# A change to a kernel

A Trainium2 kernel in raw Bass. Each change is traced through the code before it is run; then its result is given, and at the end why.

## The inputs

From the reference program:

~~~python
kernel_name = 'mk_pixart_resid_d2_seqx_r8_bb6ec2'
~~~

The reference program's inputs, by name, type and shape:

~~~text
x: float32 [32, 64, 128]
cond_1024: float32 [32, 128]
ctx_1024: float32 [32, 64, 128]
L0_xcond_W_attn: float32 [64, 256]
L0_xcond_b_attn: float32 [64]
L0_xcond_W_comb: float32 [128, 256]
L0_xcond_b_comb: float32 [128]
L0_xcond_W_ih: float32 [128, 128]
L0_xcond_b_ih: float32 [128]
L0_xcond_W_hh: float32 [128, 128]
L0_xcond_b_hh: float32 [128]
L0_xcond_W_out: float32 [128, 128]
L0_xcond_b_out: float32 [128]
L0_ffn_router_w: float32 [64, 128]
L0_ffn_e_bias: float32 [64]
L0_ffn_Wg: float32 [64, 128, 64]
L0_ffn_Wu: float32 [64, 128, 64]
L0_ffn_Wd: float32 [64, 64, 128]
L0_ffn_SWg: float32 [128, 128]
L0_ffn_SWu: float32 [128, 128]
L0_ffn_SWd: float32 [128, 128]
L1_xcond_attn1_wq: float32 [128, 1024]
L1_xcond_attn1_wk: float32 [128, 1024]
L1_xcond_attn1_wv: float32 [128, 1024]
L1_xcond_attn1_wo: float32 [1024, 128]
L1_xcond_attn1_bo: float32 [128]
L1_xcond_attn2_wq: float32 [128, 1024]
L1_xcond_attn2_wk: float32 [128, 1024]
L1_xcond_attn2_wv: float32 [128, 1024]
L1_xcond_attn2_wo: float32 [1024, 128]
L1_xcond_attn2_bo: float32 [128]
L1_xcond_ff_w1: float32 [128, 1024]
L1_xcond_ff_b1: float32 [1024]
L1_xcond_ff_w2: float32 [512, 128]
L1_xcond_ff_b2: float32 [128]
L1_xcond_norm1_w: float32 [128, 256]
L1_xcond_norm1_b: float32 [256]
L1_xcond_norm2_w: float32 [128, 256]
L1_xcond_norm2_b: float32 [256]
L1_xcond_norm3_w: float32 [128, 256]
L1_xcond_norm3_b: float32 [256]
L1_ffn_weight: float32 [128, 128]
L1_ffn_disha: float32 [64, 128]
~~~

## The kernel

This version passes the check below. Parts that the changes do not touch are left out, as marked.

~~~python
from contextlib import ExitStack
import concourse.bass as bass
from concourse import mybir
F32 = mybir.dt.float32
F16 = mybir.dt.float16
ALU = mybir.AluOpType
ACT = mybir.ActivationFunctionType
AX_X = mybir.AxisListType.X
P = 128
EPS = 1e-5
SPLIT = 4097.0
TAKEN = -3.0e38
IDLE_GAPS = 4
class Tally:
    def __init__(self, engine, sem, per):
        self.engine, self.sem, self.per = engine, sem, per
        self.base, self.n = 0, 0
    def round(self, k):
        assert self.n in (0, self.per), (self.n, self.per)
        self.base, self.n = k * self.per, 0
    def end(self):
        assert self.n == self.per, (self.n, self.per)
    def mark(self, ins):
        ins.then_inc(self.sem, 1)
        self.n += 1
    def settle(self, ins):
        self.mark(ins)
        self.engine.wait_ge(self.sem, self.base + self.n)
def build(nc, ins, out):
    B, T, D = ins["x"].shape
    L = ins["ctx_1024"].shape[1]
    E, _, I = ins["L0_ffn_Wg"].shape
    TL = P // B
    NT = T // TL
    CH = 4
    TPC = NT // CH
    SPC = T // CH
    CT = SPC * B
    PAIRS = E // 2
    NPAIR = B // 2
    G = 8
    GE = E // G
    TOPG = 4
    DH = 64
    H = ins["L1_xcond_attn1_wq"].shape[1] // DH
    HP = H // 2
# ... lines 47 to 49 left out
    with ctx:
        def sb(name, shape, dt=F32):
            return ctx.enter_context(nc.sbuf_tensor(name, shape, dt))
        def sem(name):
            return ctx.enter_context(nc.semaphore(name))
        ident = sb("ident", [P, P])
        ident16 = sb("ident16", [P, P], F16)
        ones_row = sb("ones_row", [1, P])
# ... lines 58 to 63 left out
        k_split, k_rsqrt, k_half, k_eps = (consts[:, i:i + 1] for i in range(4))
# ... lines 65 to 81 left out
        ctxT = sb("ctxT", [P, B * L])
        encC = sb("encC", [P, NPAIR, P])
        wg = sb("wg", [P, E, I])
        wu = sb("wu", [P, E, I])
        wd = sb("wd", [P, PAIRS, P])
# ... lines 87 to 94 stand in the diff
        b2_row = sb("b2_row", [1, P])
        norm_w = wo[0][:, 0:6, :].rearrange("p (n a) d -> p n (a d)", a=2)
        norm_b = sb("norm_b", [P, 6])
        ss = sb("ss", [P, 6, B])
        xtok = sb("xtok", [P, NT, P])
        xn = sb("xn", [P, NT, P])
        pick = xn[:, :, :].rearrange("p n d -> p (n d)").bitcast(F16).rearrange("p (n c) -> p n c", c=P)
# ... lines 102 to 107 stand in the diff
        (mean, var, den, rden, den_hi, den_lo) = (small[:, i, :] for i in range(6))
        ex = sb("ex", [P, 7, CT])
        raw_qk = wu[:, :, :].rearrange("p (a b) i -> p a (b i)", a=4)
# ... lines 111 to 114 left out
        rsum = sb("rsum", [B, 1])
# ... lines 116 to 128 left out
        stats = sb("stats", [P, TPC, 6])
        mv = sb("mv", [P, TPC, 2])
        rstd = sb("rstd", [P, TPC])
# ... lines 132 to 146 left out
        thcb = sb("thcb", [P, 2, 2, CT])
# ... lines 148 to 150 left out
        gu = ex[:, 3:5, :]
        hid = ex[:, 5:7, :]
        x2tok, a2tok = xn, cen
# ... lines 154 to 188 stand in the diff
        def bank(i):
            return ps[:, i, :]
        groups = []
# ... lines 192 to 210 left out
        N_RNN = len(groups)
# ... lines 212 to 216 left out
        for a in range(2):
            for g in range(4):
                heads = range(8 * (g // 2) + g % 2, 8 * (g // 2) + 8, 2)
# ... lines 220 to 226 stand in the diff
        N_SETUP = len(groups)
        def evacuated(eng, g):
            eng.wait_ge(s["setup_act"] if g % 2 else s["setup_dve"], g // 2 + 1)
        def width(items):
# ... lines 231 to 249 stand in the diff
            xv = ins["x"].rearrange("b (n t) d -> t b n d", t=TL)
            for tl in range(TL):
                sp.dma_start(xtok[tl * B:(tl + 1) * B, :, :], xv[tl]).then_inc(s["x_in"], 16)
            for a in range(2):
                sp.dma_start(ctx_tok[a * L:(a + 1) * L, :, :],
                             ins["ctx_1024"].rearrange("(j a) l d -> a l j d", a=2)[a]).then_inc(s["ctx_in"], 16)
# ... lines 256 to 261 stand in the diff
            evacuated(sp, N_SETUP - 1)
            evacuated(sp, N_SETUP - 2)
            sp.dma_start(wu[:, :, :], ins["L0_ffn_Wu"].rearrange("e h i -> h e i")).then_inc(s["moe_w_in"], 16)
            for a in range(2):
# ... lines 266 to 272 stand in the diff
                        sp.dma_start(wo[a][half * DH:(half + 1) * DH, t::2, :], view[half, t])\
                          .then_inc(s["att_w_in"], 16)
                sp.dma_start(bo_row[a][:, :], ins[f"L1_xcond_attn{a + 1}_bo"].unsqueeze(0)).then_inc(s["att_w_in"], 16)
            sp.dma_start(w1[:, :], ins["L1_xcond_ff_w1"]).then_inc(s["att_w_in"], 16)
            sp.dma_start(w2[:, :, :], ins["L1_xcond_ff_w2"].rearrange("(c p) n -> p c n", p=P)).then_inc(s["att_w_in"], 16)
            sp.dma_start(b1c[:, :], ins["L1_xcond_ff_b1"].rearrange("(c p) -> p c", p=P),
                         allow_slow_non_contiguous=True).then_inc(s["att_w_in"], 16)
            sp.dma_start(b2_row[:, :], ins["L1_xcond_ff_b2"].unsqueeze(0)).then_inc(s["att_w_in"], 16)
            outv = out.rearrange("b t d -> (b t) d").rearrange("(n p) d -> p n d", p=P)
            with sp.Fori(0, CH) as j:
# ... lines 283 to 289 stand in the diff
        @block.gpsimd
        def _(pool):
            chain = [0]
            def settle(ins_):
                chain[0] += 1
                ins_.then_inc(s["pool_chain"], 1)
                pool.wait_ge(s["pool_chain"], chain[0])
# ... lines 297 to 322 left out
            nc.gpsimd.memset(ones_row[:, :], 1.0).then_inc(s["consts_ready"], 2)
            pool.wait_ge(s["den0_ready"], 1)
            half_b = k_half.broadcast_to([P, NT])
            nc.gpsimd.tensor_tensor(den, var, half_b, ALU.pow).then_inc(s["den0_ready"], 1)
            def pool_chunk(k, c):
# ... lines 328 to 335 left out
                add, sub, mul = ALU.add, ALU.subtract, ALU.mult
# ... lines 337 to 344 left out
            pool.wait_ge(s["xn_ready"], 1)
# ... lines 346 to 350 left out
            pool.wait_ge(s["exact_ready"], CH * 17)
            pool.wait_ge(s["setup_ps"], N_RNN)
            settle(nc.gpsimd.memset(pick, 0.0))
            for half in range(2):
                view = pick[half * E:(half + 1) * E].rearrange("p n (a i) -> p n a i", a=2)
                nc.gpsimd.affine_select(out=view, in_=view, compare_op=ALU.not_equal, fill=1.0, base=0,
# ... lines 357 to 362 stand in the diff
                pool.wait_ge(s["stats_ready"], m + 1)
                t.settle(nc.gpsimd.tensor_tensor(rstd[:, :], mv[:, :, 1], k_eps.broadcast_to([P, TPC]), ALU.add))
                t.mark(nc.gpsimd.tensor_tensor(rstd[:, :], rstd[:, :], k_rsqrt.broadcast_to([P, TPC]), ALU.pow))
                for n in range(UNITS):
                    done = m * UNITS + n
                    pool.wait_ge(s["gu_ready"], done + 1)
                    if n < PAIRS:
                        pool.wait_ge(s["cb_ready"], m * PAIRS + n + 1)
                    if n >= 2:
                        pool.wait_ge(s["y_ready"], done - 1)
                    other = cbs[:, n % 2, :] if n < PAIRS else k_half.broadcast_to([P, CT])
                    nc.gpsimd.tensor_tensor(hid[:, n % 2, :], gu[:, n % 2, :], other, ALU.mult)\
                      .then_inc(s["hid_ready"], 1)
            stage(0)
# ... lines 377 to 396 stand in the diff
                for n in range(2):
                    pool.wait_ge(s["f_stats"], j * 2 + n + 1)
                    t.settle(nc.gpsimd.tensor_tensor(rstd[:, :], mv[:, :, 1], k_eps.broadcast_to([P, TPC]), ALU.add))
                    nc.gpsimd.tensor_tensor(rstd[:, :], rstd[:, :], k_rsqrt.broadcast_to([P, TPC]), ALU.pow)\
                      .then_inc(s["f_rstd"], 1)
        @block.scalar
        def _(act):
            for sbuf, name in ((raw_attn, "L0_xcond_W_attn"), (raw_comb, "L0_xcond_W_comb"), (raw_ih, "L0_xcond_W_ih"),
                               (raw_hh, "L0_xcond_W_hh"), (raw_out, "L0_xcond_W_out"), (raw_ffn, "L1_ffn_weight"),
                               (raw_cond, "cond_1024"), (raw_router, "L0_ffn_router_w")):
                act.dma_start(sbuf[:, :], ins[name]).then_inc(s["rnn_w_in"], 16)
            for t in range(2):
                act.dma_start(battn_row[:, t * L:(t + 1) * L], ins["L0_xcond_b_attn"].unsqueeze(0)).then_inc(s["rnn_w_in"], 16)
            act.dma_start(bout_row[:, :], ins["L0_xcond_b_out"].unsqueeze(0)).then_inc(s["rnn_w_in"], 16)
            act.dma_start(bcomb[:, :], ins["L0_xcond_b_comb"].unsqueeze(1)).then_inc(s["rnn_w_in"], 16)
            act.dma_start(b2col[:, 0:1], ins["L0_xcond_b_ih"].unsqueeze(1)).then_inc(s["rnn_w_in"], 16)
            act.dma_start(b2col[:, 1:2], ins["L0_xcond_b_hh"].unsqueeze(1)).then_inc(s["rnn_w_in"], 16)
            act.dma_start(ebias[:, :], ins["L0_ffn_e_bias"].partition_broadcast(P)).then_inc(s["rnn_w_in"], 16)
            for t in range(2):
                act.dma_start(dd[t * 64:(t + 1) * 64, :], ins["L1_ffn_disha"]).then_inc(s["norm_in"], 16)
            for n in range(3):
                act.dma_start(norm_w[:, n, :], ins[f"L1_xcond_norm{n + 1}_w"]).then_inc(s["norm_in"], 16)
            for n in range(3):
                act.dma_start(norm_b[:, 2 * n:2 * n + 2],
                              ins[f"L1_xcond_norm{n + 1}_b"].rearrange("(c p) -> p c", p=P),
                              allow_slow_non_contiguous=True).then_inc(s["norm_in"], 16)
            copy = nc.scalar.copy
# ... lines 424 to 430 stand in the diff
                                     accum_out=esum[:, :]).then_inc(s["exp_ready"], 1)
            def rnn_tanh(t, st):
                act.wait_ge(s["hn_ready"], t + 1)
                nc.scalar.activation(Hc[:, st, :], bank(7)[:, 64:64 + B], ACT.Tanh, bias=bh[:, :])\
                  .then_inc(s["h_ready"], 1)
            def xn_chunk(k):
                if not isinstance(k, int):
                    act.wait_ge(s["hn_ready"], k * SPC)
                nc.scalar.copy(xnc[:, :], xnT[:, bass.ds(k * CT, CT)]).then_inc(s["xnc_ready"], 1)
# ... lines 440 to 445 stand in the diff
                    act.wait_ge(s["router_ps"], m + 1)
                    nc.scalar.activation(ez[:, :, :], bank(0)[:, 0:TPC * E].rearrange("p (n e) -> p n e", e=E),
                                         ACT.Exp, scale=-1.0).then_inc(s["ez_ready"], 1)
                elif p == 6:
                    act.wait_ge(s["coefT_ps"], m + 1)
                    nc.scalar.copy(coefT[:, :], bank(4)[:, 0:256].bitcast(F16)).then_inc(s["coefT_ready"], 1)
            def unit(m, n):
                done = m * UNITS + n
                act.wait_ge(s["gu_ps"], done + 1)
                if n >= 2:
                    act.wait_ge(s["gu_ready"], done - 1)
                nc.scalar.activation(th[:, n % 2, :], bank(n % 2), ACT.Tanh, scale=0.5).then_inc(s["th_ready"], 1)
                if n < PAIRS:
                    act.wait_ge(s["cb_ps"], m * PAIRS + n + 1)
                    if n >= 2:
                        act.wait_ge(s["hid_ready"], done - 1)
                    nc.scalar.copy(cbs[:, n % 2, :], bank(4)).then_inc(s["cb_ready"], 1)
            def stage(k, m, recur):
                if recur:
                    xn_chunk(k)
                for gap in range(GAPS):
                    st, place = divmod(gap, IDLE_GAPS)
# ... lines 468 to 478 left out
            nc.scalar.copy(Hc[:, SPC - 1, :], condT).then_inc(s["h_ready"], 1)
            evacuated(act, N_RNN - 1)
            evacuated(act, N_RNN - 2)
            stage(0, None, True)
# ... lines 483 to 513 stand in the diff
                    nc.scalar.activation(th4[:, c, :], bank(4 + c), ACT.Gelu, bias=b1c[:, FC + c:FC + c + 1])\
                      .then_inc(s["f_gelu"], 1)
                act.wait_ge(s["f_nT2"], j + 1)
                nc.scalar.copy(xn2T[:, :], bank(5)).then_inc(s["f_n2"], 1)
        @block.vector
        def _(dve):
            V = nc.vector
            chain = [0]
            def settle(ins_):
                chain[0] += 1
                ins_.then_inc(s["dve_setup"], 1)
                dve.wait_ge(s["dve_setup"], chain[0])
            add, sub, mul = ALU.add, ALU.subtract, ALU.mult
# ... lines 527 to 550 left out
            V.tensor_scalar(small[:, 6, :], var, 1.0, None, mul).then_inc(s["den0_ready"], 1)
            dve.wait_ge(s["den0_ready"], 2)
# ... lines 553 to 574 left out
            settle(V.reciprocal(rden, den))
            V.tensor_tensor(xn[:, :, :], cen[:, :, :], rden.unsqueeze(2).broadcast_to([P, NT, P]), mul)\
# ... lines 577 to 584 stand in the diff
            settle(V.tensor_tensor(w_eff[:, :], w_T2[:, P:2 * P], dd[:, :], add))
            rt = Tally(dve, s["rnn_dve"], SPC)
            pt = Tally(dve, s["pro_dve"], 84)
            ut = Tally(dve, s["unit_dve"], UNITS)
            def rnn(t, place):
# ... lines 590 to 593 left out
                elif place == 1:
# ... lines 595 to 599 left out
                    V.tensor_tensor(eb[:, :], bank(7)[:, 0:B], ebmask[:, :], mul).then_inc(s["eb_ready"], 1)
# ... lines 601 to 604 left out
            def part(m, p):
                if p == 0:
                    dve.wait_ge(s["exact_ready"], (m + 1) * 17)
# ... lines 608 to 690 left out
            def unit(m, n):
                done = m * UNITS + n
                dve.wait_ge(s["th_ready"], done + 1)
                if n > 0:
                    dve.wait_ge(s["gu_ready"], done)
                ut.settle(V.scalar_tensor_tensor(ga[:, :], th[:, n % 2, :], 1.0, bank(n % 2), add, mul))
                if n >= 2:
                    dve.wait_ge(s["hid_ready"], done - 1)
                V.tensor_tensor(gu[:, n % 2, :], ga[:, :], bank(2 + n % 2), mul).then_inc(s["gu_ready"], 1)
            def stage(k, m, recur):
# ... lines 701 to 705 left out
                for gap in range(GAPS + 1):
                    st, place = divmod(gap, IDLE_GAPS)
# ... lines 708 to 714 left out
                if m is not None:
                    dve.wait_ge(s["gu_ready"], (m + 1) * UNITS)
                    dve.wait_ge(s["y_ready"], (m + 1) * UNITS)
                    dst = xT[:, :, bass.ds(m * SPC, SPC)].rearrange("p b t -> p t b")
                    dve.wait_ge(s["x1T_ready"], m + 1)
                    V.tensor_tensor(dst, dst, bank(5).rearrange("p (t b) -> p t b", b=B), add)\
                     .then_inc(s["x2_ready"], 1)
            stage(0, None, True)
            with dve.Fori(0, CH - 1) as m:
                stage(m + 1, m, True)
            stage(CH, CH - 1, False)
            evacuated(dve, n_norm)
# ... lines 727 to 781 stand in the diff
                a2 = a2tok[:, bass.ts(j, TPC), :]
                x2 = x2tok[:, bass.ts(j, TPC), :]
                def norm4(n, src):
                    for t in range(TPC):
                        ft.mark(V.bn_stats(stats[:, t, :], src[:, t, :]))
                    dve.wait_ge(s["f_dve"], ft.base + ft.n)
# ... lines 788 to 820 left out
        def _(pe):
            mm = nc.tensor.matmul
            need = {"rnn_w_in": 16 * 15, "ctx_in": 32, "xn_ready": 1, "qk_in": 64,
                    "norm_in": 16 * 8}
            def setup(g):
                what, items, dst, after = groups[g]
                if what != "none":
                    pe.wait_ge(s[what], need[what])
                if after is not None:
                    evacuated(pe, after)
                    evacuated(pe, after - 1)
                if g >= 8:
                    evacuated(pe, g - 8)
                for n, (col, item) in enumerate(items):
                    if item[0] == "t":
                        in_ = item[1]
                        k = in_.shape[0]
                        last = nc.tensor.transpose(bank(g % 8)[:, col:col + k], in_, ident[0:k, 0:k])
                    else:
                        last = mm(bank(g % 8)[:, col:col + item[2].shape[-1]], item[1], item[2], start=True, stop=True)
                last.then_inc(s["setup_ps"], 1)
# ... lines 842 to 903 left out
            def unit(m, n):
                done = m * UNITS + n
# ... lines 906 to 914 left out
                mm(bank(2 + n % 2), b, xn2T[:, :], start=True, stop=True).then_inc(s["gu_ps"], 1)
# ... lines 916 to 927 left out
            def stage(k, m, recur):
                kk[0] = k
                for gap in range(GAPS + 2):
                    st, place = divmod(gap, IDLE_GAPS)
# ... lines 932 to 940 left out
                if m is not None:
                    pe.wait_ge(s["x2_ready"], m + 1)
            stage(0, None, True)
            with pe.Fori(0, CH - 1) as m:
# ... lines 945 to 998 stand in the diff
                    last = nc.tensor.transpose(bank(0)[:, t * P:(t + 1) * P], xn2c[:, t, :], ident[:, :])
                last.then_inc(s["f_nT"], 1)
# ... lines 1001 to 1035 left out
~~~

## The check

Each version is built for the chip and then run in the instruction-level simulator with its race detector on. The run must end, and the outputs must be finite and agree with the reference within bounds. A version can fail by a data race, a semaphore race, a deadlock, NaN or inf, wrong values, a read of memory that it has not written, or a refusal by the build. The simulator fills memory that was never written with NaN and refuses most reads of bytes that still belong to an earlier tile.

## Change 1, to the kernel above

~~~diff
--- before.py
+++ after.py
@@ -87,8 +87,8 @@
         swg = sb("swg", [P, P])
         swu = sb("swu", [P, P])
         swd = sb("swd", [P, P])
-        M = [sb(f"M{a}", [P, H, P]) for a in range(2)]
-        wv = [sb(f"wv{a}", [P, H * DH]) for a in range(2)]
+        M = [sb(f"M{a}", [P, 2, H, P], F16) for a in range(2)]
+        wv = sb("wv", [P, 2, 2, H * DH], F16)
         wo = [sb(f"wo{a}", [P, HP, P]) for a in range(2)]
         bo_row = [sb(f"bo_row{a}", [1, P]) for a in range(2)]
         b1c = sb("b1c", [P, 2 * FC])
@@ -102,6 +102,7 @@
         cen = sb("cen", [P, NT, P])
         xnT = sb("xnT", [P, NT * P])
         xT = sb("xT", [P, B, T])
+        wv32 = xT[:, :, :].rearrange("p (a b) t -> p a (b t)", a=2)
         Hc = sb("Hc", [P, SPC, B])
         xnc = sb("xnc", [P, CT])
         small = sb("small", [P, 24, NT])
@@ -154,35 +155,42 @@
         wg_f, wu_f, wd_f = (w[:, :, :].rearrange("p a b -> p (a b)") for w in (wg, wu, wd))
         th4 = wd_f[:, 0:FC * CT].rearrange("p (c n) -> p c n", n=CT)
         hid4 = wd_f[:, FC * CT:].rearrange("p (c n) -> p c n", n=CT)
-        x2s = sb("x2s", [P, P])
-        ctxs = sb("ctxs", [P, P])
-        xin = sb("xin", [P, P])
-        r1 = sb("r1", [P, P])
-        nrm = sb("nrm", [P, P])
-        hT = sb("hT", [P, P])
-        ast = sb("ast", [P, 6])
-        amv = sb("amv", [P, 2])
-        arstd = sb("arstd", [P, 1])
-        Gs = wg_f[:, 0:2048].rearrange("p (b h q) -> p b h q", b=2, q=64)
-        Vbd = wg_f[:, 2048:4096].rearrange("p (b h d) -> p b h d", b=2, d=P)
-        Pm, Pn = (wu_f[:, i * 1024:(i + 1) * 1024].rearrange("p (b h k) -> p b h k", b=2, k=64) for i in range(2))
-        amax = sb("amax", [P, 2, HP])
-        asum = sb("asum", [P, 2, HP])
-        PT = wu_f[:, 2048:3072].rearrange("p (b r d) -> p b r d", b=2, d=P)
-        OT = wu_f[:, 3072:4096].rearrange("p (h b q) -> p h b q", b=2, q=64)
+        def stream(x, gv, pp, po):
+            g16 = gv[:, 0:2048].bitcast(F16).rearrange("p (x b h q) -> p x b h q", x=2, b=2, q=64)
+            t = {"G": g16, "V": gv[:, 2048:4096].rearrange("p (b h d) -> p b h d", b=2, d=P),
+                 "Pm": pp[:, 0:1024].rearrange("p (b h k) -> p b h k", b=2, k=64),
+                 "Pn": pp[:, 1024:2048].rearrange("p (b h k) -> p b h k", b=2, k=64),
+                 "PT": po[:, 0:1024].rearrange("p (b r d) -> p b r d", b=2, d=P),
+                 "OT": po[:, 1024:2048].rearrange("p (h b q) -> p h b q", b=2, q=64)}
+            few = thcb[:, 0 if x == "A" else 1, :, :].rearrange("p a b -> p (a b)")
+            for n, name in enumerate(("x2s", "ctx32", "xin", "r1", "nrm", "h32", "h", "c")):
+                t[name] = few[:, n * P:(n + 1) * P]
+            for name in ("h", "c"):
+                t[name] = t[name].bitcast(F16).rearrange("p (x d) -> p x d", x=2)
+            for name, n in (("st", 6), ("mv", 2), ("rstd", 1)):
+                t[name] = sb(f"{x}_{name}_sb", [P, n])
+            for name in ("amax", "asum"):
+                t[name] = sb(f"{x}_{name}_sb", [P, 2, HP])
+            t["small"] = 0 if x == "A" else 1
+            return t
+        enc_f = encC[:, :, :].rearrange("p j d -> p (j d)")
+        streams = {"A": stream("A", wg_f, wd_f[:, 0:2048], wd_f[:, 2048:4096]),
+                   "B": stream("B", wu_f, xnT, enc_f)}
         ps = ctx.enter_context(nc.psum_tensor("ps", [P, 8, 512], F32))
         s = {n: sem(n) for n in (
             "consts_ready", "waited_apart", "pick_ready", "x_in", "rnn_w_in", "ctx_in", "moe_w_in", "att_w_in", "qk_in", "norm_in", "out_stored",
-            "setup_ps", "setup_dve", "setup_act", "dve_setup", "den0_ready", "den_ready", "xn_ready", "pool_chain", "exact_ready",
+            "setup_ps", "setup_dve", "setup_act", "split_hi", "dve_setup", "den0_ready", "den_ready", "xn_ready", "pool_chain", "exact_ready",
             "xnc_ready", "logits_ready", "nmax_ready", "exp_ready", "diag_ready", "eT_ready", "eb_ready",
             "comb_ps_ready", "comb_ready", "hn_ready", "h_ready", "rnn_dve",
             "wout_ps", "flags_ready", "cnt_ready", "stats_ready", "rstd_ready", "norm_ready", "tr_ready",
             "x1T_ready", "xn2T_ready", "router_ps", "ez_ready", "coef_ready", "coefT_ps", "coefT_ready",
             "pro_dve", "gu_ps", "cb_ps", "th_ready", "cb_ready", "gu_ready", "hid_ready", "y_ready", "x2_ready",
             "unit_dve",
-            "a_slices", "a_x2T", "a_xin", "a_stats", "a_rstd", "a_norm", "a_nT", "a_hT", "a_Gps", "a_Gdve", "a_Gact",
-            "a_Vps", "a_V", "a_Sps", "a_sub", "a_exp", "a_rsum", "a_P", "a_PTps", "a_PT", "a_Ops", "a_O",
-            "a_Wps", "a_dve", "a_pool", "vbd_zero",
+            "att_done", "vbd_zero", "wv_in", "wv_split",
+            *(f"{x}_{y}" for x in "AB" for y in (
+                "slices", "ctx_split", "x2_ps", "stats", "rstd", "norm", "nT_ps", "h32", "h_hi", "h_lo", "G_ps", "G_hi", "G_lo",
+                "V_ps", "V_sb", "S_ps", "sub", "exp", "rsum", "P_ready", "PT_ps", "PT_sb", "O_ps", "O_dve", "O_act",
+                "W_ps", "dve", "pool")),
             "f_stats", "f_rstd", "f_norm", "f_nT", "f_hT", "f_up", "f_gelu", "f_hid", "f_down", "f_nT2", "f_n2", "f_last", "f_dve", "f_pool", "f_out")}
         def apart(eng):
             eng.sem_inc(s["waited_apart"], 1)
@@ -220,7 +228,7 @@
                 groups.append(("none", [((h % 8 // 2) * P, ("m", big[64 * (h % 2):64 * (h % 2) + 64, 2 * a, h // 2, :],
                                                        big[64 * (h % 2):64 * (h % 2) + 64, 2 * a + 1, h // 2, :]))
                                         for h in heads],
-                               M[a][:, heads[0]:heads[-1] + 1:2, :], N_RNN + 8 - 1))
+                               (M[a], heads[0]), N_RNN + 8 - 1))
         n_norm = len(groups)
         groups.append(("norm_in", [(j * B, ("m", norm_w[:, j // 2, (j % 2) * P:(j % 2 + 1) * P], condT))
                                    for j in range(6)], ss[:, :, :].rearrange("p a b -> p (a b)"), 2))
@@ -231,19 +239,37 @@
             last, what = items[-1]
             n = what[1].shape[0] if what[0] == "t" else what[2].shape[-1]
             return last + n
-        def evac(eng, copy, g, post=None):
+        def splits(g):
+            return isinstance(groups[g][2], tuple)
+        def evac_split(dve, g):
+            m, h0 = groups[g][2]
+            hi, lo = (m[:, x, h0:h0 + 7:2, :] for x in range(2))
+            src = bank(g % 8).rearrange("p (a b) -> p a b", b=P)
+            dve.wait_ge(s["setup_ps"], g + 1)
+            nc.vector.tensor_copy(hi, src).then_inc(s["split_hi"], 1)
+            dve.wait_ge(s["split_hi"], g - N_RNN - 7)
+            nc.vector.tensor_tensor(lo, src, hi, ALU.subtract)\
+              .then_inc(s["setup_act"] if g % 2 else s["setup_dve"], 1)
+        def evac(eng, copy, g):
             need, items, dst, _ = groups[g]
             eng.wait_ge(s["setup_ps"], g + 1)
-            src = bank(g % 8)[:, 0:width(items)]
-            if len(dst.shape) == 3:
-                src = src.rearrange("p (a b) -> p a b", b=P)
-            copy(dst, src).then_inc(s["setup_act"] if g % 2 else s["setup_dve"], 1)
+            copy(dst, bank(g % 8)[:, 0:width(items)]).then_inc(s["setup_act"] if g % 2 else s["setup_dve"], 1)
         GAPS = IDLE_GAPS * SPC
         PRO = {0: 0, 1: 1, 3: 2, 5: 3, 7: 4, 9: 5, 12: 6}
         UNITS = PAIRS + 1
         U0, U1 = 13, 60
         unit_gap = [U0 + (n * (U1 - U0)) // (UNITS - 1) for n in range(UNITS)]
         units_at = {g: [n for n in range(UNITS) if unit_gap[n] == g] for g in range(GAPS + 4)}
+        ROUNDS = NPAIR // 2
+        def turns(eng, half):
+            def body(i, before):
+                for a in range(2):
+                    half(("A", i, a), ("B", i, 0) if a else before)
+                    half(("B", i, a), ("A", i, a))
+            body(0, None)
+            with eng.Fori(0, ROUNDS - 1) as j:
+                body(j + 1, ("B", j, 1))
+            half(None, ("B", ROUNDS - 1, 1))
         block = ctx.enter_context(nc.Block())
         @block.sync
         def _(sp):
@@ -256,6 +282,8 @@
             for a in range(2):
                 for j, w in enumerate(("wq", "wk")):
                     sp.dma_start(raw_qk[:, 2 * a + j, :], ins[f"L1_xcond_attn{a + 1}_{w}"]).then_inc(s["qk_in"], 16)
+            for a in range(2):
+                sp.dma_start(wv32[:, a, :], ins[f"L1_xcond_attn{a + 1}_wv"]).then_inc(s["wv_in"], 16)
             sp.dma_start(wg[:, :, :], ins["L0_ffn_Wg"].rearrange("e h i -> h e i")).then_inc(s["moe_w_in"], 16)
             for sbuf, name in ((swg, "L0_ffn_SWg"), (swu, "L0_ffn_SWu"), (swd, "L0_ffn_SWd")):
                 sp.dma_start(sbuf[:, :], ins[name]).then_inc(s["moe_w_in"], 16)
@@ -266,7 +294,6 @@
                 sp.dma_start(wd[a * I:(a + 1) * I, :, :],
                              ins["L0_ffn_Wd"].rearrange("(n a) i h -> a i n h", a=2)[a]).then_inc(s["moe_w_in"], 16)
             for a in range(2):
-                sp.dma_start(wv[a][:, :], ins[f"L1_xcond_attn{a + 1}_wv"]).then_inc(s["att_w_in"], 16)
                 for half in range(2):
                     view = ins[f"L1_xcond_attn{a + 1}_wo"].rearrange("(r A s d) n -> A s d r n", A=2, s=2, d=DH)
                     for t in range(2):
@@ -283,7 +310,7 @@
                 sp.wait_ge(s["f_out"], j + 1)
                 sp.dma_start(outv[:, bass.ts(j, TPC), :], x2tok[:, bass.ts(j, TPC), :]).then_inc(s["out_stored"], 16)
             sp.wait_ge(s["out_stored"], 16 * CH)
-        ATT_DMAS = 2 * (1 + 4 + 1) + 4
+        ATT_DMAS = 2 * (4 + 1) + 4
         RNN_DMAS = 16
         MOE_DMAS = 7
         NORM_DMAS = 6
@@ -357,6 +384,10 @@
                                         pattern=[[-2, PAIRS], [-1, 2], [0, I]], channel_multiplier=1)\
                   .then_inc(s["pick_ready"], 1)
             pool.wait_ge(s["pick_ready"], 2)
+            pool.wait_ge(s["wv_in"], 32)
+            settle(nc.gpsimd.tensor_copy(wv[:, :, 0, :], wv32))
+            nc.gpsimd.tensor_tensor(wv[:, :, 1, :], wv32, wv[:, :, 0, :], ALU.subtract).then_inc(s["wv_split"], 1)
+            pool.wait_ge(s["wv_split"], 1)
             def stage(m):
                 t = Tally(pool, s["rstd_ready"], 2)
                 t.round(m)
@@ -377,20 +408,32 @@
             with pool.Fori(0, CH - 1) as m:
                 stage(m + 1)
             pool.wait_ge(s["y_ready"], CH * UNITS)
-            nc.gpsimd.memset(Vbd[:, :, :, :], 0.0).then_inc(s["vbd_zero"], 1)
-            with pool.Fori(0, NPAIR) as i:
-                t = Tally(pool, s["a_pool"], 3)
-                t.round(i)
-                for n in range(3):
-                    pool.wait_ge(s["a_stats"], i * 3 + n + 1)
-                    t.settle(nc.gpsimd.tensor_tensor(arstd[:, :], amv[:, 1:2], k_eps, ALU.add))
-                    nc.gpsimd.tensor_tensor(arstd[:, :], arstd[:, :], k_rsqrt, ALU.pow).then_inc(s["a_rstd"], 1)
-                    if n > 0:
-                        for b in range(2):
-                            pool.wait_ge(s["a_rsum"], i * 4 + (n - 1) * 2 + b + 1)
-                            nc.gpsimd.tensor_tensor(Pn[:, b, :, :], Pm[:, b, :, :],
-                                                    asum[:, b, :].unsqueeze(2).broadcast_to([P, HP, 64]), ALU.mult)\
-                              .then_inc(s["a_P"], 1)
+            for x in "AB":
+                nc.gpsimd.memset(streams[x]["V"], 0.0).then_inc(s["vbd_zero"], 1)
+            pool.wait_ge(s["vbd_zero"], 2)
+            def half(first, last):
+                if first is None:
+                    return
+                x, i, a = first
+                t, q = streams[x], 2 * i + a
+                tally = tallies[x]
+                if a == 0:
+                    tally.round(i)
+                    pool.wait_ge(s[f"{x}_slices"], 2 * i + 2)
+                    nc.gpsimd.tensor_tensor(t["c"][:, 1, :], t["ctx32"][:, :], t["c"][:, 0, :], ALU.subtract)\
+                      .then_inc(s[f"{x}_ctx_split"], 1)
+                for n in ((0, 1) if a == 0 else (2,)):
+                    pool.wait_ge(s[f"{x}_stats"], 3 * i + n + 1)
+                    tally.settle(nc.gpsimd.tensor_tensor(t["rstd"][:, :], t["mv"][:, 1:2], k_eps, ALU.add))
+                    nc.gpsimd.tensor_tensor(t["rstd"][:, :], t["rstd"][:, :], k_rsqrt, ALU.pow)\
+                      .then_inc(s[f"{x}_rstd"], 1)
+                for b in range(2):
+                    pool.wait_ge(s[f"{x}_rsum"], 2 * q + b + 1)
+                    nc.gpsimd.tensor_tensor(t["Pn"][:, b], t["Pm"][:, b],
+                                            t["asum"][:, b, :].unsqueeze(2).broadcast_to([P, HP, 64]), ALU.mult)\
+                      .then_inc(s[f"{x}_P_ready"], 1)
+            tallies = {x: Tally(pool, s[f"{x}_pool"], 3) for x in "AB"}
+            turns(pool, half)
             with pool.Fori(0, CH) as j:
                 t = Tally(pool, s["f_pool"], 2)
                 t.round(j)
@@ -424,7 +467,8 @@
             def setup(g):
                 evac(act, copy, g)
             for g in range(1, N_SETUP, 2):
-                setup(g)
+                if not splits(g):
+                    setup(g)
             def rnn_exp(t):
                 act.wait_ge(s["nmax_ready"], t + 1)
                 nc.scalar.activation(e_sb[:, :], bank(6)[0:B, 0:2 * L], ACT.Exp, bias=nmax[:, :],
@@ -440,6 +484,7 @@
             def part(m, p):
                 if p == 3:
                     act.wait_ge(s["tr_ready"], 2 * m + 1)
+                    act.wait_ge(s["wv_split"], 1)
                     nc.scalar.copy(xT[:, :, bass.ds(m * SPC, SPC)].rearrange("p b t -> p t b"),
                                    bank(1).rearrange("p (t b) -> p t b", b=B)).then_inc(s["x1T_ready"], 1)
                 elif p == 4:
@@ -483,31 +528,48 @@
             with act.Fori(0, CH - 1) as m:
                 stage(m + 1, m, True)
             stage(CH, CH - 1, False)
-            with act.Fori(0, NPAIR) as i:
-                act.wait_ge(s["x2_ready"], CH)
-                nc.scalar.copy(x2s[:, :], xT[:, :, :].rearrange("p b t -> p (b t)")[:, bass.ts(i, P)]).then_inc(s["a_slices"], 1)
-                nc.scalar.copy(ctxs[:, :], ctxT[:, bass.ts(i, P)]).then_inc(s["a_slices"], 1)
-                act.wait_ge(s["vbd_zero"], 1)
-                for a in range(2):
-                    q = i * 2 + a
-                    for g in (1, 3):
-                        act.wait_ge(s["a_Gps"], q * 4 + g + 1)
-                        nc.scalar.copy(Gs[:, :, 4 * g:4 * g + 4, :].rearrange("p b h q -> p h b q"),
-                                       bank(2 + g).rearrange("p (h b q) -> p h b q", h=4, b=2)).then_inc(s["a_Gact"], 1)
-                    act.wait_ge(s["a_Vps"], q + 1)
+            act.wait_ge(s["x2_ready"], CH)
+            act.wait_ge(s["vbd_zero"], 2)
+            xT_f = xT[:, :, :].rearrange("p b t -> p (b t)")
+            def half(first, last):
+                if first is not None:
+                    x, i, a = first
+                    t, q = streams[x], 2 * i + a
+                    pair = i * 2 + (x == "B")
+                    if a == 0:
+                        nc.scalar.copy(t["x2s"][:, :], xT_f[:, bass.ts(pair, P)]).then_inc(s[f"{x}_slices"], 1)
+                        nc.scalar.copy(t["ctx32"][:, :], ctxT[:, bass.ts(pair, P)])
+                        nc.scalar.copy(t["c"][:, 0, :], ctxT[:, bass.ts(pair, P)]).then_inc(s[f"{x}_slices"], 1)
+                    act.wait_ge(s[f"{x}_h32"], 2 * q + 2)
+                    nc.scalar.copy(t["h"][:, 0, :], t["h32"][:, :]).then_inc(s[f"{x}_h_hi"], 1)
+                    for g in range(4):
+                        act.wait_ge(s[f"{x}_G_ps"], 4 * q + g + 1)
+                        nc.scalar.copy(t["G"][:, 0, :, 4 * g:4 * g + 4, :].rearrange("p b h q -> p h b q"),
+                                       bank(2 + g).rearrange("p (h b q) -> p h b q", h=4, b=2)).then_inc(s[f"{x}_G_hi"], 1)
+                if last is not None:
+                    y, i2, a2 = last
+                    u, r = streams[y], 2 * i2 + a2
+                    for b in range(2):
+                        act.wait_ge(s[f"{y}_PT_ps"], 2 * r + b + 1)
+                        nc.scalar.copy(u["PT"][:, b], bank(6 + b).rearrange("p (r x) -> p r x", x=P))\
+                          .then_inc(s[f"{y}_PT_sb"], 1)
+                if first is not None:
+                    act.wait_ge(s[f"{x}_V_ps"], q + 1)
                     for b in range(2):
                         for A in range(2):
-                            src = ps[64 * b:64 * b + 64, 6:8, :].rearrange("p k (r a x) -> p (k r) a x", a=2, x=2 * DH)
+                            src = ps[64 * b:64 * b + 64, 2:4, :].rearrange("p k (r a x) -> p (k r) a x", a=2, x=2 * DH)
                             nc.scalar.copy(
-                                Vbd[64 * A:64 * A + 64, b, :, 64 * A:64 * A + 64].rearrange("p (r t) x -> p r t x", t=2),
-                                src[:, :, A, :].rearrange("p r (t x) -> p r t x", t=2)).then_inc(s["a_V"], 1)
+                                t["V"][64 * A:64 * A + 64, b, :, 64 * A:64 * A + 64].rearrange("p (r t) x -> p r t x", t=2),
+                                src[:, :, A, :].rearrange("p r (t x) -> p r t x", t=2)).then_inc(s[f"{x}_V_sb"], 1)
+                if last is not None:
+                    act.wait_ge(s[f"{y}_O_ps"], 2 * r + 2)
+                    nc.scalar.copy(u["OT"][:, :, 1, :], bank(7).rearrange("p (h x) -> p h x", x=64)).then_inc(s[f"{y}_O_act"], 1)
+                if first is not None:
                     for b in range(2):
-                        act.wait_ge(s["a_sub"], q * 2 + b + 1)
-                        nc.scalar.activation(Pm[:, b, :, :], Pm[:, b, :, :], ACT.Exp, scale=1.0 / DH ** 0.5)\
-                          .then_inc(s["a_exp"], 1)
-                    for b in range(2):
-                        act.wait_ge(s["a_PTps"], q * 2 + b + 1)
-                        nc.scalar.copy(PT[:, b, :, :], bank(4 + b).rearrange("p (r x) -> p r x", x=P)).then_inc(s["a_PT"], 1)
+                        act.wait_ge(s[f"{x}_sub"], 2 * q + b + 1)
+                        nc.scalar.activation(t["Pm"][:, b], t["Pm"][:, b], ACT.Exp, scale=1.0 / DH ** 0.5)\
+                          .then_inc(s[f"{x}_exp"], 1)
+            turns(act, half)
             with act.Fori(0, CH) as j:
                 for c in range(FC):
                     act.wait_ge(s["f_up"], j * 2 * FC + 2 * c + 2)
@@ -577,8 +639,11 @@
              .then_inc(s["xn_ready"], 1)
             def setup(g):
                 evac(dve, V.tensor_copy, g)
-            for g in range(0, N_SETUP, 2):
-                setup(g)
+            for g in range(N_SETUP):
+                if splits(g):
+                    evac_split(dve, g)
+                elif g % 2 == 0:
+                    setup(g)
             settle(V.tensor_tensor(bh[:, :], b2col[:, 0:1], b2col[:, 1:2], add))
             dve.wait_ge(s["norm_in"], 16 * 8)
             evacuated(dve, 2)
@@ -727,55 +792,69 @@
             for j in range(6):
                 last = V.tensor_scalar(ss[:, j, :], ss[:, j, :], norm_b[:, j:j + 1], 1.0 if j % 2 == 0 else 0.0, add, add)
                 settle(last)
-            at = Tally(dve, s["a_dve"], 15)
-            with dve.Fori(0, NPAIR) as i:
-                at.round(i)
-                dve.wait_ge(s["a_x2T"], i + 1)
-                x2ps = bank(0)[:, 0:P]
-                x2 = x2tok[:, bass.ds(i, 1), :].rearrange("p n d -> p (n d)")
-                at.settle(V.tensor_copy(x2, x2ps))
-                def stats_of(x, n):
-                    at.settle(V.bn_stats(ast[:, :], x))
-                    apart(dve)
-                    V.bn_aggr(amv[:, :], ast[:, :]).then_inc(s["a_stats"], 1)
-                    dve.wait_ge(s["a_rstd"], i * 3 + n + 1)
-                stats_of(x2ps, 0)
-                at.settle(V.tensor_scalar(xin[:, :], x2ps, amv[:, 0:1], arstd[:, :], sub, mul))
-                a2 = a2tok[:, bass.ds(i, 1), :].rearrange("p n d -> p (n d)")
-                for a, (res, new) in enumerate(((xin[:, :], r1[:, :]), (r1[:, :], a2))):
-                    q = i * 2 + a
-                    stats_of(res, a + 1)
-                    V.tensor_scalar(nrm[:, :], res, amv[:, 0:1], arstd[:, :], sub, mul).then_inc(s["a_norm"], 1)
-                    dve.wait_ge(s["a_nT"], q + 1)
+            tallies = {x: Tally(dve, s[f"{x}_dve"], 14) for x in "AB"}
+            def half(first, last):
+                if first is not None:
+                    x, i, a = first
+                    t, q = streams[x], 2 * i + a
+                    pair = i * 2 + (x == "B")
+                    small = bank(t["small"])
+                    tally = tallies[x]
+                    def stats_of(v, n):
+                        tally.settle(V.bn_stats(t["st"][:, :], v))
+                        apart(dve)
+                        V.bn_aggr(t["mv"][:, :], t["st"][:, :]).then_inc(s[f"{x}_stats"], 1)
+                        dve.wait_ge(s[f"{x}_rstd"], 3 * i + n + 1)
+                    if a == 0:
+                        tally.round(i)
+                        dve.wait_ge(s[f"{x}_x2_ps"], i + 1)
+                        x2ps = small[:, 128:256]
+                        tally.settle(V.tensor_copy(x2tok[:, bass.ds(pair, 1), :].rearrange("p n d -> p (n d)"), x2ps))
+                        stats_of(x2ps, 0)
+                        tally.settle(V.tensor_scalar(t["xin"][:, :], x2ps, t["mv"][:, 0:1], t["rstd"][:, :], sub, mul))
+                    res = t["xin"] if a == 0 else t["r1"]
+                    stats_of(res[:, :], a + 1)
+                    V.tensor_scalar(t["nrm"][:, :], res[:, :], t["mv"][:, 0:1], t["rstd"][:, :], sub, mul)\
+                     .then_inc(s[f"{x}_norm"], 1)
+                    dve.wait_ge(s[f"{x}_nT_ps"], q + 1)
                     for b in range(2):
-                        V.tensor_scalar(hT[:, b * 64:(b + 1) * 64], bank(1)[:, b * 64:(b + 1) * 64],
-                                        ss[:, 2 * a, bass.ds(i * 2 + b, 1)], ss[:, 2 * a + 1, bass.ds(i * 2 + b, 1)],
-                                        mul, add).then_inc(s["a_hT"], 1)
-                    for g in (0, 2):
-                        dve.wait_ge(s["a_Gps"], q * 4 + g + 1)
-                        V.tensor_copy(Gs[:, :, 4 * g:4 * g + 4, :].rearrange("p b h q -> p h b q"),
-                                      bank(2 + g).rearrange("p (h b q) -> p h b q", h=4, b=2)).then_inc(s["a_Gdve"], 1)
+                        V.tensor_scalar(t["h32"][:, b * 64:(b + 1) * 64], small[:, b * 64:(b + 1) * 64],
+                                        ss[:, 2 * a, bass.ds(pair * 2 + b, 1)], ss[:, 2 * a + 1, bass.ds(pair * 2 + b, 1)],
+                                        mul, add).then_inc(s[f"{x}_h32"], 1)
+                    dve.wait_ge(s[f"{x}_h_hi"], q + 1)
+                    V.tensor_tensor(t["h"][:, 1, :], t["h32"][:, :], t["h"][:, 0, :], sub).then_inc(s[f"{x}_h_lo"], 1)
+                    for g in range(4):
+                        dve.wait_ge(s[f"{x}_G_hi"], 4 * q + g + 1)
+                        lo, hi = (t["G"][:, n, :, 4 * g:4 * g + 4, :].rearrange("p b h q -> p h b q") for n in (1, 0))
+                        V.tensor_tensor(lo, bank(2 + g).rearrange("p (h b q) -> p h b q", h=4, b=2), hi, sub)\
+                         .then_inc(s[f"{x}_G_lo"], 1)
+                if last is not None:
+                    y, i2, a2 = last
+                    u, r = streams[y], 2 * i2 + a2
+                    dve.wait_ge(s[f"{y}_O_ps"], 2 * r + 1)
+                    V.tensor_copy(u["OT"][:, :, 0, :], bank(6).rearrange("p (h x) -> p h x", x=64)).then_inc(s[f"{y}_O_dve"], 1)
+                if first is not None:
                     for b in range(2):
-                        dve.wait_ge(s["a_Sps"], q * 2 + b + 1)
-                        S = bank(2 + b).rearrange("p (h k) -> p h k", k=64)
-                        at.settle(V.tensor_reduce(amax[:, b, :], S, AX_X, ALU.max))
-                        V.tensor_tensor(Pm[:, b, :, :], S, amax[:, b, :].unsqueeze(2).broadcast_to([P, HP, 64]), sub)\
-                         .then_inc(s["a_sub"], 1)
+                        dve.wait_ge(s[f"{x}_S_ps"], 2 * q + b + 1)
+                        S = bank(4 + b).rearrange("p (h k) -> p h k", k=64)
+                        tally.settle(V.tensor_reduce(t["amax"][:, b, :], S, AX_X, ALU.max))
+                        V.tensor_tensor(t["Pm"][:, b], S, t["amax"][:, b, :].unsqueeze(2).broadcast_to([P, HP, 64]), sub)\
+                         .then_inc(s[f"{x}_sub"], 1)
                     for b in range(2):
-                        dve.wait_ge(s["a_exp"], q * 2 + b + 1)
-                        at.settle(V.tensor_reduce(asum[:, b, :], Pm[:, b, :, :], AX_X, add))
-                        V.reciprocal(asum[:, b, :], asum[:, b, :]).then_inc(s["a_rsum"], 1)
-                    for b in range(2):
-                        dve.wait_ge(s["a_Ops"], q * 2 + b + 1)
-                        V.tensor_copy(OT[:, :, b, :], bank(6 + b).rearrange("p (h x) -> p h x", x=64)).then_inc(s["a_O"], 1)
-                    dve.wait_ge(s["a_Wps"], q + 1)
-                    last = V.tensor_tensor(new, bank(1)[:, 128:256], res, add)
-                    if a == 0:
-                        at.settle(last)
+                        dve.wait_ge(s[f"{x}_exp"], 2 * q + b + 1)
+                        tally.settle(V.tensor_reduce(t["asum"][:, b, :], t["Pm"][:, b], AX_X, add))
+                        V.reciprocal(t["asum"][:, b, :], t["asum"][:, b, :]).then_inc(s[f"{x}_rsum"], 1)
+                if last is not None:
+                    dve.wait_ge(s[f"{y}_W_ps"], r + 1)
+                    w = bank(u["small"])[:, 256:384]
+                    if a2 == 0:
+                        tallies[y].settle(V.tensor_tensor(u["r1"][:, :], w, u["xin"][:, :], add))
                     else:
-                        at.mark(last)
-                dve.wait_ge(s["a_dve"], at.base + at.n)
-                at.end()
+                        pair2 = i2 * 2 + (y == "B")
+                        V.tensor_tensor(a2tok[:, bass.ds(pair2, 1), :].rearrange("p n d -> p (n d)"), w, u["r1"][:, :], add)\
+                         .then_inc(s["att_done"], 1)
+            turns(dve, half)
+            dve.wait_ge(s["att_done"], NPAIR)
             ft = Tally(dve, s["f_dve"], 18)
             with dve.Fori(0, CH) as j:
                 ft.round(j)
@@ -945,54 +1024,79 @@
                 stage(m + 1, m, True)
             stage(CH, CH - 1, False)
             pe.wait_ge(s["att_w_in"], 16 * ATT_DMAS)
-            with pe.Fori(0, NPAIR) as i:
-                pe.wait_ge(s["a_slices"], i * 2 + 2)
-                nc.tensor.transpose(bank(0)[:, 0:P], x2s[:, :], ident[:, :]).then_inc(s["a_x2T"], 1)
-                for a in range(2):
-                    q = i * 2 + a
-                    src = hT if a == 0 else ctxs
-                    pe.wait_ge(s["a_norm"], q + 1)
-                    nc.tensor.transpose(bank(1)[:, 0:P], nrm[:, :], ident[:, :]).then_inc(s["a_nT"], 1)
-                    pe.wait_ge(s["a_hT"], q * 2 + 2)
+            pe.wait_ge(s["wv_split"], 1)
+            HALVES = ((0, 0), (0, 1), (1, 0))
+            def half(first, last):
+                if first is not None:
+                    x, i, a = first
+                    t, q = streams[x], 2 * i + a
+                    small = bank(t["small"])
+                    if a == 0:
+                        pe.wait_ge(s[f"{x}_slices"], 2 * i + 1)
+                        nc.tensor.transpose(small[:, 128:256], t["x2s"][:, :], ident[:, :]).then_inc(s[f"{x}_x2_ps"], 1)
+                    pe.wait_ge(s[f"{x}_norm"], q + 1)
+                    nc.tensor.transpose(small[:, 0:128], t["nrm"][:, :], ident[:, :]).then_inc(s[f"{x}_nT_ps"], 1)
+                    src = t["h"] if a == 0 else t["c"]
+                    if a == 1:
+                        pe.wait_ge(s[f"{x}_ctx_split"], i + 1)
+                    o = {"A": "B", "B": "A"}[x]
+                    if last is not None:
+                        _, i2, a2 = last
+                        pe.wait_ge(s[f"{o}_V_sb"], 4 * (2 * i2 + a2) + 4)
+                        pe.wait_ge(s[f"{o}_sub"], 2 * (2 * i2 + a2) + 2)
+                    pe.wait_ge(s[f"{x}_h_lo"], q + 1)
                     for g in range(4):
                         for h in range(4):
-                            last = mm(bank(2 + g)[:, h * P:(h + 1) * P], M[a][:, 4 * g + h, :], hT[:, :],
-                                      start=True, stop=True)
-                        last.then_inc(s["a_Gps"], 1)
+                            for n, (u, v) in enumerate(HALVES):
+                                m = mm(bank(2 + g)[:, h * P:(h + 1) * P], M[a][:, u, 4 * g + h, :], t["h"][:, v, :],
+                                       start=(n == 0), stop=(n == 2))
+                        m.then_inc(s[f"{x}_G_ps"], 1)
+                if last is not None:
+                    y, i2, a2 = last
+                    u_, r = streams[y], 2 * i2 + a2
+                    for b in range(2):
+                        pe.wait_ge(s[f"{y}_P_ready"], 2 * r + b + 1)
+                        for k in range(HP // 2):
+                            m = nc.tensor.transpose(bank(6 + b)[:, k * P:(k + 1) * P],
+                                                    u_["Pn"][:, b, 2 * k:2 * k + 2, :].rearrange("p h k -> p (h k)"),
+                                                    ident[:, :])
+                        m.then_inc(s[f"{y}_PT_ps"], 1)
+                if first is not None:
+                    pe.wait_ge(s[f"{x}_G_lo"], 4 * q + 2)
                     for v in range(2):
-                        last = mm(bank(6 + v), src[:, :], wv[a][:, v * 512:(v + 1) * 512], start=True, stop=True)
-                    last.then_inc(s["a_Vps"], 1)
-                    pe.wait_ge(s["a_Gdve"], q * 2 + 2)
-                    pe.wait_ge(s["a_Gact"], q * 2 + 2)
+                        for n, (u, w) in enumerate(HALVES):
+                            m = mm(bank(2 + v), src[:, u, :], wv[:, a, w, v * 512:(v + 1) * 512],
+                                   start=(n == 0), stop=(n == 2))
+                    m.then_inc(s[f"{x}_V_ps"], 1)
+                if last is not None:
+                    pe.wait_ge(s[f"{y}_V_sb"], 4 * r + 4)
+                    for b in range(2):
+                        pe.wait_ge(s[f"{y}_PT_sb"], 2 * r + b + 1)
+                        for k in range(HP // 2):
+                            for n in range(2):
+                                h = 2 * k + n
+                                m = mm(bank(6 + b)[:, h * 64:(h + 1) * 64], u_["V"][:, b, h, :],
+                                       u_["PT"][:, b, k, n * 64:(n + 1) * 64], start=True, stop=True)
+                        m.then_inc(s[f"{y}_O_ps"], 1)
+                if first is not None:
+                    pe.wait_ge(s[f"{x}_G_lo"], 4 * q + 4)
                     for b in range(2):
                         for h in range(HP):
-                            last = mm(bank(2 + b)[:, h * 64:(h + 1) * 64],
-                                      Gs[:, b, 2 * h:2 * h + 2, :].rearrange("p h q -> p (h q)"),
-                                      src[:, b * 64:(b + 1) * 64], start=True, stop=True)
-                        last.then_inc(s["a_Sps"], 1)
-                    for b in range(2):
-                        pe.wait_ge(s["a_P"], q * 2 + b + 1)
-                        for r in range(HP // 2):
-                            last = nc.tensor.transpose(bank(4 + b)[:, r * P:(r + 1) * P],
-                                                       Pn[:, b, 2 * r:2 * r + 2, :].rearrange("p h k -> p (h k)"),
-                                                       ident[:, :])
-                        last.then_inc(s["a_PTps"], 1)
-                    pe.wait_ge(s["a_V"], q * 4 + 4)
-                    for b in range(2):
-                        pe.wait_ge(s["a_PT"], q * 2 + b + 1)
-                        for r in range(HP // 2):
-                            for t in range(2):
-                                h = 2 * r + t
-                                last = mm(bank(6 + b)[:, h * 64:(h + 1) * 64], Vbd[:, b, h, :],
-                                          PT[:, b, r, t * 64:(t + 1) * 64], start=True, stop=True)
-                        last.then_inc(s["a_Ops"], 1)
-                    pe.wait_ge(s["a_O"], q * 2 + 2)
-                    w = bank(1)[:, 128:256]
-                    mm(w, ones_row[:, :], bo_row[a][:, :], start=True, stop=False)
+                            for n, (u, v) in enumerate(HALVES):
+                                m = mm(bank(4 + b)[:, h * 64:(h + 1) * 64],
+                                       t["G"][:, u, b, 2 * h:2 * h + 2, :].rearrange("p h q -> p (h q)"),
+                                       src[:, v, b * 64:(b + 1) * 64], start=(n == 0), stop=(n == 2))
+                        m.then_inc(s[f"{x}_S_ps"], 1)
+                if last is not None:
+                    pe.wait_ge(s[f"{y}_O_dve"], r + 1)
+                    pe.wait_ge(s[f"{y}_O_act"], r + 1)
+                    w = bank(u_["small"])[:, 256:384]
+                    mm(w, ones_row[:, :], bo_row[a2][:, :], start=True, stop=False)
                     for h in range(HP):
-                        last = mm(w, OT[:, h, :, :].rearrange("p b q -> p (b q)"), wo[a][:, h, :],
-                                  start=False, stop=(h == HP - 1))
-                    last.then_inc(s["a_Wps"], 1)
+                        m = mm(w, u_["OT"][:, h, :, :].rearrange("p b q -> p (b q)"), wo[a2][:, h, :],
+                               start=False, stop=(h == HP - 1))
+                    m.then_inc(s[f"{y}_W_ps"], 1)
+            turns(pe, half)
             with pe.Fori(0, CH) as j:
                 pe.wait_ge(s["f_norm"], j * 2 * TPC + TPC)
                 for t in range(TPC):
~~~

### Trace

1. The diff, hunk by hunk.
 - Tiles: `M[a]` becomes F16 `[P, 2, H, P]` and `wv` becomes one F16 tile; `wv32` views `xT`.
 - `stream(...)` places two working sets over `wg`/`wd`/`thcb[:,0]` and `wu`/`xnT`/`encC`/`thcb[:,1]`. Semaphores become A_/B_ sets.
 - Setup: M groups carry a tuple; `evac_split` on Vector; `evac` loses its 3-D branch; `turns` added.
 - Sync: two `wv_in` DMAs into `wv32`; `ATT_DMAS` changes.
 - Pool splits `wv`, clears both V tiles, runs `half`.
 - Scalar skips split groups, waits `wv_split`, runs `half`.
 - Vector evacuates splits and runs `half`. Tensor runs `half` with small banks 0 and 1, G in 2..5, V in 2..3, S in 4..5, PT and O in 6..7.

2. Shapes. The 64-wide query blocks, 512-wide banks and 128 partitions give T=64, B=32, CT=512, NPAIR=16, ROUNDS=8, H=16, HP=8. `xT` holds 2048 floats, so `wv32` is `[P,2,1024]`. `few` has 1024 floats for eight 128-wide names. G is 2048 floats seen as 4096 F16 = 2·2·16·64. `xnT` and `encC` hold 2048 each. All views fit. M stays 16 KiB and wv 8 KiB; six 512-byte tiles go, so space shrinks.

3. DMA count. Per `a`: four `wo` and one `bo`, plus four more transfers: 2·5+4 = 14 = `ATT_DMAS`. Consistent.

4. Can `xT` be overwritten while it still holds raw wv? Pool waits `wv_in` 32, settles the high half, then the low half raises `wv_split`; Scalar waits `wv_split` before its `x1T_ready` copy. That closes the printed writers. Whether an unprinted view uses `xT` during setup is not visible.

5. Setup semaphores. The first split has g = N_RNN+8, so `wait_ge(s["split_hi"], 1)` matches. `setup_act` now gets increments from Vector and Scalar. PE gates each split with `after = N_RNN+7`, so Scalar's earlier odd groups are counted first. A norm group evacuated by Scalar could overtake later splits only if n_norm is odd; the printed waits reaching past those values then ask for the full total. No printed wait is met early. Destinations of the unprinted groups, relevant to the dropped 3-D branch, are left out.

6. Tallies. Vector per stream and round: a=0 gives copy, bn_stats, xin, bn_stats, two max, two sum = 8; the r1 settle makes 9; a=1 adds 1+2+2 = 14. Pool: 2+1 = 3. Both match their constants, and `round` meets n = 14 or 3.

7. Is there a deadlock? Half 1, (A,0,0) alone: x2, stats, norm, nT, h32, h_hi, h_lo, G_ps, G_hi, G_lo, V_ps, S_ps, sub, exp, rsum, P_ready; no ring. Half 2, (B,0,0) with last (A,0,0): PE does G for B, PT for A, V for B, O for A, S for B, W for A. Scalar does G_hi, PT, V, O_act, exp. Vector does G_lo, O_dve, S, sums, W. Each wait is served by an earlier position on the other queues. The drain half has only `last`; it also runs through.

8. Are banks 2..7 reused safely? V into 2,3 waits `G_lo` 4q+2, and `G_lo` itself follows `G_hi`. S into 4,5 waits 4q+4. The next G waits the other stream's `V_sb` and `sub`. O into 6+b waits `PT_sb`. The next PT follows PE's own waits on `O_dve` and `O_act`. Each G group is read by Scalar first, then by Vector after `G_hi`, so those reads do not meet either. Accumulation groups run one after another within a bank, so a new start spoils no open sum.

9. SBUF reuse between rounds. `c` for (A,i,1) is last read by PE's S in half 3 of the round; Scalar rewrites it after `B_sub` of half 4, which follows in PE order. Pn, PT and OT are rewritten only after PE has passed their readers. `thcb` is taken after `x2_ready` CH and `vbd_zero` 2, after `th` and `cbs` are spent. These hold.

10. Small banks: `small[:,0:128]` nT, `128:256` x2, `256:384` W, all in one 2 KiB bank per stream. The nT transpose waits `norm`, which Vector issues after its read of the previous W of that stream. Does the x2 transpose have such a guard? Its only wait is `pe.wait_ge(s[f"{x}_slices"], 2 * i + 1)`.

11. Run the round boundary. Half 4 of round 0 is first (B,0,1), last (A,0,1). PE ends with W for A into bank 0 columns 256:384, raising `A_W_ps` to 2. PE's next instructions are half (A,1,0): wait `A_slices` ≥ 3, then transpose into bank 0 columns 128:256. Vector ends half 4 with `dve.wait_ge(s["A_W_ps"], 2)` and a `tensor_tensor` reading bank 0 columns 256:384, raising only `att_done`.

12. Could `A_slices` carry the missing order? Scalar's third increment comes from copying `x2s`, issued after its exp for (B,0,1), which waited `B_sub` 4. Vector's `sub` for B stands before the W add, with two reductions and reciprocals between them. Nothing Scalar waits on follows the W add. `att_done` is waited on by Vector alone, after the loop. So no path leads from Vector's read of bank 0 to PE's x2 write. `A_W_ps` releases Vector at the very moment when PE moves on to the transpose, so overlap is also likely in time.

13. The bytes are disjoint, but the bank and all four quadrants are shared. The Trainium skill's PSUM page states that a TensorE write and a VectorE read on one bank and quadrant collide even at disjoint columns, and that the hardware does not arbitrate. The removed code kept x2 in bank 0 and W in bank 1. The same gap occurs in stream B at bank 1: W for (B,0,1) ends half (A,1,0), and x2 for (B,1,0) follows at once. It repeats every round.

14. At a=1 there is no x2 transpose and nT waits `norm`, so halves within a round are clean. After the last round, the feed-forward transpose into bank 0 needs `f_norm`, which Vector issues after `att_done`.

15. Forecast: the unordered x2 transpose against Vector's W read in one bank, first met at the start of round 1, is the leading fault. It exists on every schedule as a missing order. What remains open is whether the detector counts disjoint columns of a bank, and the unprinted setup lines. A bank conflict is expected.

Verdict before the run: it fails with a data race (chance of passing: 30 in 100).

### Result

The version failed with a data race.

~~~text
PsumBankConflict: PSUM bank conflict (core 0): DVE READ(ps) and the earlier PE WRITE(ps) both use PSUM bank 0, partitions 0-31, and nothing orders them: the earlier instruction is PE instruction #2744 and engine DVE is only synchronized with PE instructions through #2743.
Prior Instruction I-6417 :  PE Matmult wait:S[A_slices]>=R[PE_tmp_6414] out=[dt.float32@ps_set+128:[[4096, 128], [1, 128]]] in=[dt.float32@ident_set:[[128, 128], [1, 128]], dt.float32@thcb_set:[[2048, 128], [1, 128]]] start_tensor_calc=True stop_tensor_calc=True is_transpose=True tile_size=(128, 128) tile_position=(0, 0)  update:S[A_x2_ps]++1
Current Instruction I-3565 : DVE TensorTensor wait:S[A_W_ps]>=2 out=[dt.float32@cen_set:[[2048, 128], [1, 128]]] in=[dt.float32@ps_set+256:[[4096, 128], [1, 128]], dt.float32@thcb_set+384:[[2048, 128], [1, 128]]] op=AluOpType.add  update:S[att_done]++1
~~~

## Trying a fix

Steps 10 to 13 found this. PE instruction #2744 is the transpose into `ps_set+128`, gated by `A_slices` alone. DVE, synchronized only through #2743, reads `ps_set+256` in the add that waits `A_W_ps` >= 2 and raises `att_done`. The transpose must wait for that count. Stream B has the same gap.

~~~diff
--- before.py
+++ after.py
@@ -1033,4 +1033,6 @@
                     small = bank(t["small"])
                     if a == 0:
+                        if not isinstance(i, int):
+                            pe.wait_ge(s["att_done"], 2 * i - 1 if x == "A" else 2 * i)
                         pe.wait_ge(s[f"{x}_slices"], 2 * i + 1)
                         nc.tensor.transpose(small[:, 128:256], t["x2s"][:, :], ident[:, :]).then_inc(s[f"{x}_x2_ps"], 1)
~~~

`att_done` rises in the order A, B, A, B, so the preceding round's add of a stream is count 2i-1 for A and 2i for B. PE has already issued the W product that each add needs, so no ring forms. Round 0 has no earlier add and skips the wait. The later increments come from the same engine, in order. A fault in the feed-forward part or wrong values could still be hidden; the other printed bank reuses look ordered. Chance of passing: 84 in 100.

The patched version passed the check.

The run confirms that the `att_done` waits order the x2 transposes for both streams; the patched version was not run on a chip. The patch cures the fault. Counts 2i-1 and 2i are exactly the same stream's previous final add. The patch takes back no part of the change.

## Why change 1 failed

The deciding rule is the one in the Trainium skill's page "PSUM — Partial Sum Buffer": a TensorE write and a VectorE read in one bank and quadrant collide even at disjoint columns, unarbitrated. Before the change the x2 transpose went to bank 0, whose last Vector read preceded `a_norm`; W lay in bank 1, where the next nT write waited for `a_norm`. A chip would be harmed whenever the two overlap; not run there.

The trace in hindsight. The forecast was right. Steps 11 and 12 decided it, and both hold. The counts of 14 Vector and 3 Pool ticks per round, `B_sub` 4, `A_W_ps` 2 and 14 attention DMAs also hold. The result settles the doubt in step 15: the checker does count disjoint columns of one bank. Step 14 went too far in calling the halves within a round clean: stream B's gap, as step 13 places it, lies between the first and second halves of a round, where W for (B,i-1,1) is followed by the x2 transpose for (B,i,0). Step 5 (parity of `n_norm`, unprinted groups), step 4 (unseen views of `xT`) and step 14 (the `f_norm` increments) rested on left-out lines. The same gap traced for stream B in bank 1 is not named by the message; the patched version closes it with the wait for `att_done` at 2i.

To carry over. When a software-pipelined rewrite packs several PSUM regions into one bank, check for every TensorE write, inside a round as well as at its boundary, that it is ordered against each access by another engine to any column of that bank in the same quadrants.
